# A change to a kernel

A Trainium2 kernel in Tile for eight cores. Each change is traced through the code before it is run; then its result is given, and at the end why.

## The inputs

From the reference program:

~~~python
kernel_name = 'mk_perceiver_d1_seqx_r4_82156e'
~~~

The reference program's inputs, by name, type and shape, before any split over the cores:

~~~text
x: bfloat16 [64, 32, 256]
ctx_1024: bfloat16 [64, 257, 256]
L0_xattn_Wk: bfloat16 [256, 256]
L0_xattn_Wv: bfloat16 [256, 256]
L0_xattn_bv: bfloat16 [256]
L0_xattn_Wq: bfloat16 [256, 256]
L0_xattn_bq: bfloat16 [256]
L0_xattn_Wo: bfloat16 [256, 256]
L0_xattn_bo: bfloat16 [256]
L0_attn_w_qkv: bfloat16 [256, 3072]
L0_attn_w_gate: bfloat16 [256, 1024]
L0_attn_w_out: bfloat16 [1024, 256]
L0_ffn_gate_w: bfloat16 [8, 256]
L0_ffn_w1: bfloat16 [8, 1024, 256]
L0_ffn_w2: bfloat16 [8, 256, 1024]
L0_ffn_w3: bfloat16 [8, 1024, 256]
~~~

## The kernel

This version passes the check below.

~~~python
import numpy as np
import ml_dtypes
from concourse import mybir
from concourse.libnrt import PhysicalAddress
from concourse.replica_groups import get_dma_mask_from_physical, logical_to_physical_core_id
BF = mybir.dt.bfloat16
F32 = mybir.dt.float32
U32 = mybir.dt.uint32
ACT = mybir.ActivationFunctionType
OP = mybir.AluOpType
AX = mybir.AxisListType
GROUPS = [list(range(8))]
ALL = ("core_a", "core_b", "hbm")
EPS = 1e-5
CAP = 128
def input_shard_spec():
    return {
        "x": (ALL, None, None),
        "ctx_1024": (ALL, None, None),
        "L0_ffn_w1": (ALL, None, None),
        "L0_ffn_w2": (ALL, None, None),
        "L0_ffn_w3": (ALL, None, None),
    }
def _constants():
    p = np.arange(128)
    eye = (p[:, None] == p[None, :])
    batch_of = (p[:, None] // 32 == np.arange(4)[None, :])
    causal = (p[:, None] // 32 == p[None, :] // 32) & (p[:, None] <= p[None, :])
    before = p[:, None] < p[None, :]
    slots = np.broadcast_to(np.arange(1, 2 * CAP + 1)[None, :], (128, 2 * CAP))
    experts = np.broadcast_to(np.arange(8)[None, :], (128, 8))
    early = np.concatenate([eye, batch_of], axis=1)
    late = np.concatenate([causal, before, np.ones((128, 128)), slots, experts], axis=1)
    return early.astype(ml_dtypes.bfloat16), late.astype(ml_dtypes.bfloat16)
def kernel(tc, ins, outs):
    nc = tc.nc
    pe, dve, act, pool = nc.tensor, nc.vector, nc.scalar, nc.gpsimd
    out = outs[0]
    early_np, late_np = _constants()
    early_d = nc.inline_tensor(early_np, name="early_consts")
    late_d = nc.inline_tensor(late_np, name="late_consts")
    with tc.sbuf_pool(name="sb", bufs=1) as sb, \
            tc.sbuf_pool(name="wk", bufs=2) as wk, \
            tc.psum_pool(name="ps", bufs=5) as ps, \
            tc.psum_pool(name="pt", bufs=3) as pt, \
            tc.manual_schedule(engines={mybir.EngineType.PE, mybir.EngineType.Activation, mybir.EngineType.DVE}):
        def bank(name):
            return ps.tile([128, 512], F32, name=name, tag="mm")
        def tbank(name):
            return pt.tile([128, 1024], BF, name=name, tag="tp")
        early = sb.tile([128, 132], BF, name="early")
        late = sb.tile([128, 3 * 128 + 2 * CAP + 8], BF, name="late")
        xin = sb.tile([128, 2, 256], BF, name="xin")
        wq = sb.tile([128, 2, 256], BF, name="wq")
        wk_ = sb.tile([128, 2, 256], BF, name="wkx")
        wv = sb.tile([128, 2, 256], BF, name="wv")
        wo = sb.tile([128, 2, 256], BF, name="wo")
        rows = sb.tile([1, 3, 256], BF, name="rows")
        ctx = [sb.tile([128, 4, 2, 256], BF, name=f"ctx{t}") for t in range(2)]
        cl = [sb.tile([4, 256], BF, name=f"cl{t}") for t in range(2)]
        gw = sb.tile([8, 256], BF, name="gw")
        wqkv = [sb.tile([128, 2, 1024], BF, name=f"wqkv{c}") for c in range(3)]
        wgate = sb.tile([128, 2, 1024], BF, name="wgate")
        wout = sb.tile([128, 8, 256], BF, name="wout")
        w1 = sb.tile([128, 8, 256], BF, name="w1")
        w3 = sb.tile([128, 8, 256], BF, name="w3")
        w2 = sb.tile([128, 2, 1024], BF, name="w2")
        def two(ap):
            return ap.rearrange("(a p) d -> p a d", p=128)
        ld = nc.sync.dma_start
        def load_ctx(b, q):
            q(out=ctx[b // 4][:, b % 4], in_=ins["ctx_1024"][b, 0:256, :].rearrange("(k p) d -> p k d", p=128))
        sc = act.dma_start
        ld(out=xin[:], in_=two(ins["x"][:].rearrange("b t d -> (b t) d")))
        sc(out=early[:], in_=early_d[:])
        load_ctx(0, ld)
        load_ctx(1, sc)
        ld(out=wq[:], in_=two(ins["L0_xattn_Wq"][:]))
        sc(out=wk_[:], in_=two(ins["L0_xattn_Wk"][:]))
        ld(out=rows[:, 0, :], in_=ins["L0_xattn_bq"][:].unsqueeze(0))
        load_ctx(2, ld)
        load_ctx(3, ld)
        for t in range(2):
            ld(out=cl[t][:], in_=ins["ctx_1024"][4 * t:4 * t + 4, 256, :])
        for b in range(4, 8):
            load_ctx(b, ld)
        ld(out=wo[:], in_=two(ins["L0_xattn_Wo"][:]))
        ld(out=rows[:, 1, :], in_=ins["L0_xattn_bv"][:].unsqueeze(0))
        ld(out=wv[:], in_=two(ins["L0_xattn_Wv"][:]))
        ld(out=rows[:, 2, :], in_=ins["L0_xattn_bo"][:].unsqueeze(0))
        ld(out=gw[:], in_=ins["L0_ffn_gate_w"][:])
        for c in range(2):
            ld(out=wqkv[c][:], in_=two(ins["L0_attn_w_qkv"][:, 1024 * c:1024 * c + 1024]))
        ld(out=wqkv[2][:], in_=two(ins["L0_attn_w_qkv"][:, 2048:3072]))
        ld(out=wgate[:], in_=two(ins["L0_attn_w_gate"][:]))
        ld(out=late[:], in_=late_d[:])
        ld(out=wout[:], in_=two(ins["L0_attn_w_out"][:]))
        ld(out=w1[:], in_=two(ins["L0_ffn_w1"][0]))
        ld(out=w3[:], in_=two(ins["L0_ffn_w3"][0]))
        ld(out=w2[:], in_=two(ins["L0_ffn_w2"][0]))
        ident = early[:, 0:128]
        batch_of = early[:, 128:132]
        causal = late[:, 0:128]
        before = late[:, 128:256]
        ones = late[:, 256:384]
        slots = late[:, 384:384 + 2 * CAP]
        experts = late[:, 384 + 2 * CAP:]
        causal4 = causal.unsqueeze(1).to_broadcast([128, 4, 128])
        warm = sb.tile([128, 512], BF, name="warm")
        dve.memset(warm[:], 0.0)
        one_row = sb.tile([1, 128], BF, name="one_row")
        dve.memset(one_row[:], 1.0)
        neg_half = sb.tile([128, 1], F32, name="neg_half")
        dve.memset(neg_half[:], -0.5)
        vv = sb.tile([128, 2, 16, 65], BF, name="vv")
        dve.memset(vv[:, :, :, 64:65], 1.0)
        everys = [sb.tile([128, 8, 2, 128], BF, name=f"every{dh}") for dh in range(2)]
        identf = sb.tile([128, 128], F32, name="identf")
        def keep_warm(n, rhs):
            wp = bank("warm_ps")
            for i in range(n):
                pe.matmul(wp[:], warm[:, 0:128], rhs, start=True, stop=True)
        def stats(src, tag):
            mv = sb.tile([128, 2], F32, name=f"mv_{tag}")
            rs = sb.tile([128, 1], F32, name=f"rs_{tag}")
            st = sb.tile([128, 6], F32, name=f"st_{tag}")
            dve.bn_stats(st[:], src)
            dve.bn_aggr(mv[:], st[:])
            dve.tensor_scalar(rs[:], mv[:, 1:2], EPS, None, op0=OP.add)
            pool.tensor_tensor(rs[:], rs[:], neg_half[:], op=OP.pow)
            return mv, rs
        def normalize(dst, src, mv, rs):
            dve.tensor_scalar(dst, src, mv[:, 0:1], rs[:], op0=OP.subtract, op1=OP.mult)
        def transpose_tok(src, dst, tag, copy):
            tb = tbank(f"tb_{tag}")
            for h in range(2):
                pe.transpose(tb[:, h * 128:h * 128 + 128], src[:, h * 128:h * 128 + 128], ident)
            copy(dst, tb[:, 0:256].rearrange("p (h t) -> p h t", h=2))
        amat = sb.tile([128, 2, 256], BF, name="amat")
        mmat = sb.tile([128, 2, 256], BF, name="mmat")
        woT = sb.tile([128, 2, 256], BF, name="woT")
        qb = sb.tile([128, 2], F32, name="qb")
        crow = sb.tile([1, 256], BF, name="crow")
        cb = sb.tile([128, 256], BF, name="cb")
        cols = sb.tile([128, 4], BF, name="cols")
        xc = sb.tile([128, 2, 256], F32, name="xc")
        x1 = sb.tile([128, 2, 256], F32, name="x1")
        x2 = sb.tile([128, 2, 256], F32, name="x2")
        ctxT = [sb.tile([128, 2, 4, 257], BF, name=f"ctxT{t}") for t in range(2)]
        xnT = [sb.tile([128, 2, 128], BF, name=f"xnT{t}") for t in range(2)]
        qT = [sb.tile([128, 2, 128], BF, name=f"qT{t}") for t in range(2)]
        pr = [sb.tile([128, 257], BF, name=f"pr{t}") for t in range(2)]
        pl = [sb.tile([128, 4], BF, name=f"pl{t}") for t in range(2)]
        sm = [sb.tile([128, 1], F32, name=f"sm{t}") for t in range(2)]
        rc = [sb.tile([128, 1], F32, name=f"rc{t}") for t in range(2)]
        pT = [sb.tile([128, 2, 128], BF, name=f"pT{t}") for t in range(2)]
        plT = [sb.tile([4, 128], BF, name=f"plT{t}") for t in range(2)]
        oT = [sb.tile([128, 2, 128], BF, name=f"oT{t}") for t in range(2)]
        def fold_qk():
            amat_ps = bank("amat_ps")
            for dh in range(2):
                for eh in range(2):
                    pe.matmul(amat_ps[:, dh * 256:dh * 256 + 256], wq[:, eh, dh * 128:dh * 128 + 128], wk_[:, eh, :], start=(eh == 0), stop=(eh == 1))
            act.copy(amat[:], amat_ps[:].rearrange("p (a d) -> p a d", a=2))
        def bias_cols(j):
            col_ps = bank(f"col_ps{j}")
            for eh in range(2):
                pe.matmul(col_ps[:, eh:eh + 1], rows[0:1, j, eh * 128:eh * 128 + 128], one_row[0:1, 0:1], start=True, stop=True)
            act.copy(cols[:, 2 * j:2 * j + 2], col_ps[:, 0:2])
        def fold_bq():
            qb_ps = bank("qb_ps")
            for dh in range(2):
                for eh in range(2):
                    pe.matmul(qb_ps[:, dh:dh + 1], wk_[:, eh, dh * 128:dh * 128 + 128], cols[:, eh:eh + 1], start=(eh == 0), stop=(eh == 1))
            act.copy(qb[:], qb_ps[:, 0:2])
        def transpose_wo():
            tb = tbank("woT")
            for eh in range(2):
                for fh in range(2):
                    pe.transpose(tb[:, eh * 256 + fh * 128:eh * 256 + fh * 128 + 128], wo[:, fh, eh * 128:eh * 128 + 128], ident)
            act.copy(woT[:], tb[:, 0:512].rearrange("p (a d) -> p a d", a=2))
        def fold_vo():
            mmat_ps = bank("mmat_ps")
            for dh in range(2):
                for eh in range(2):
                    pe.matmul(mmat_ps[:, dh * 256:dh * 256 + 256], wv[:, eh, dh * 128:dh * 128 + 128], woT[:, eh, :], start=(eh == 0), stop=(eh == 1))
            act.copy(mmat[:], mmat_ps[:].rearrange("p (a d) -> p a d", a=2))
        def fold_bias():
            crow_ps = bank("crow_ps")
            for eh in range(2):
                pe.matmul(crow_ps[0:1, 0:256], cols[:, 2 + eh:3 + eh], woT[:, eh, :], start=(eh == 0), stop=False)
            pe.matmul(crow_ps[0:1, 0:256], one_row[0:1, 0:1], rows[0:1, 2, :], start=False, stop=True)
            act.copy(crow[:], crow_ps[0:1, 0:256])
        def bias_rows():
            cb_ps = bank("cb_ps")
            pe.matmul(cb_ps[:, 0:256], one_row[0:1, :], crow[:], start=True, stop=True)
            act.copy(cb[:], cb_ps[:, 0:256])
            for t in range(2):
                pool.tensor_tensor(xc[:, t], xin[:, t], cb[:], op=OP.add)
        def queries(t):
            q_ps = bank(f"q_ps{t}")
            for oh in range(2):
                for dh in range(2):
                    pe.matmul(q_ps[:, oh * 128:oh * 128 + 128], amat[:, dh, oh * 128:oh * 128 + 128], xnT[t][:, dh, :], start=(dh == 0), stop=(dh == 1))
            for oh in range(2):
                dve.tensor_scalar(qT[t][:, oh, :], q_ps[:, oh * 128:oh * 128 + 128], qb[:, oh:oh + 1], 1.0 / 16.0, op0=OP.add, op1=OP.mult)
        def last_keys():
            tb = tbank("clT")
            for t in range(2):
                for dh in range(2):
                    pe.transpose(tb[:, (t * 2 + dh) * 4:(t * 2 + dh) * 4 + 4], cl[t][:, dh * 128:dh * 128 + 128], ident[0:4, 0:4])
            for t in range(2):
                act.copy(ctxT[t][:, :, :, 256], tb[:, t * 8:t * 8 + 8].rearrange("p (h b) -> p h b", h=2))
        def context(t, b2):
            tb = tbank(f"ctxT{t}{b2}")
            tv = tb[:].rearrange("p (h b k) -> p h b k", h=2, b=2)
            for bi in range(2):
                for kt in range(2):
                    for dh in range(2):
                        pe.transpose(tv[:, dh, bi, kt * 128:kt * 128 + 128], ctx[t][:, 2 * b2 + bi, kt, dh * 128:dh * 128 + 128], ident)
            for dh in range(2):
                eng = dve.tensor_copy if dh == 0 else act.copy
                eng(ctxT[t][:, dh, 2 * b2:2 * b2 + 2, 0:256], tv[:, dh])
        def softmax(t):
            sp = bank(f"s_ps{t}")
            for b in range(4):
                for dh in range(2):
                    pe.matmul(sp[32 * b:32 * b + 32, 0:257], qT[t][:, dh, 32 * b:32 * b + 32], ctxT[t][:, dh, b, :], start=(dh == 0), stop=(dh == 1), tile_position=(0, 32 * b))
            nm = wk.tile([128, 1], F32, name=f"nm{t}", tag=f"nm{t}")
            dve.tensor_reduce(nm[:], sp[:, 0:257], axis=AX.X, op=OP.max, negate=True)
            act.activation(pr[t][:], sp[:, 0:257], ACT.Exp, bias=nm[:], scale=1.0, accum_out=sm[t][:])
        def last_probs(t):
            dve.tensor_tensor(pl[t][:], batch_of, pr[t][:, 256:257].to_broadcast([128, 4]), op=OP.mult)
            dve.reciprocal(rc[t][:], sm[t][:])
        def probs(t):
            tb = tbank(f"pT{t}")
            for kt in range(2):
                pe.transpose(tb[:, kt * 128:kt * 128 + 128], pr[t][:, kt * 128:kt * 128 + 128], ident)
            pe.transpose(tb[0:4, 256:384], pl[t][:], ident)
            dve.tensor_copy(pT[t][:], tb[:, 0:256].rearrange("p (k t) -> p k t", k=2))
            act.copy(plT[t][:], tb[0:4, 256:384])
        def gather(t):
            o_ps = bank(f"o_ps{t}")
            for dh in range(2):
                pe.matmul(o_ps[:, dh * 128:dh * 128 + 128], cl[t][:, dh * 128:dh * 128 + 128], plT[t][:], start=True, stop=False, skip_group_check=True)
                for b in range(4):
                    for kt in range(2):
                        pe.matmul(o_ps[:, dh * 128 + 32 * b:dh * 128 + 32 * b + 32], ctx[t][:, b, kt, dh * 128:dh * 128 + 128], pT[t][:, kt, 32 * b:32 * b + 32], start=False, stop=(kt == 1), skip_group_check=True)
            act.copy(oT[t][:], o_ps[:, 0:256].rearrange("p (h t) -> p h t", h=2))
        def project(t):
            a_ps = bank(f"a_ps{t}")
            for dh in range(2):
                pe.matmul(a_ps[:, 0:256], oT[t][:, dh, :], mmat[:, dh, :], start=(dh == 0), stop=(dh == 1))
            dve.scalar_tensor_tensor(x1[:, t], a_ps[:, 0:256], rc[t][:], xc[:, t], op0=OP.mult, op1=OP.add)
        gg = sb.tile([128, 2, 16, 64], BF, name="gg")
        xbT = [sb.tile([128, 2, 128], BF, name=f"xbT{t}") for t in range(2)]
        qk = [sb.tile([128, 8, 2, 128], BF, name=f"qk{t}") for t in range(2)]
        og = [sb.tile([128, 16, 64], BF, name=f"og{t}") for t in range(2)]
        ogT = [sb.tile([128, 8, 128], BF, name=f"ogT{t}") for t in range(2)]
        ams = {}
        exs = {}
        def features(t, j2):
            f_ps = bank(f"f_ps{t}{j2}")
            for ji in range(2):
                j = 2 * j2 + ji
                for s in range(2):
                    for dh in range(2):
                        pe.matmul(f_ps[:, (2 * ji + s) * 128:(2 * ji + s) * 128 + 128], wqkv[s][:, dh, j * 128:j * 128 + 128], xbT[t][:, dh, :], start=(dh == 0), stop=(dh == 1))
            ex = wk.tile([128, 512], BF, name=f"ex{t}{j2}", tag="ex", bufs=4)
            act.activation(ex[:], f_ps[:], ACT.Exp)
            exs[t, j2] = ex, f_ps
        def elu(t, j2):
            ex, f_ps = exs[t, j2]
            dve.tensor_scalar(ex[:], ex[:], 1.0, None, op0=OP.min)
            dve.scalar_tensor_tensor(qk[t][:, 2 * j2:2 * j2 + 2].rearrange("p j s t -> p (j s t)"), f_ps[:], 1.0, ex[:], op0=OP.add, op1=OP.max)
        def values(t, c):
            v_ps = bank(f"v_ps{t}{c}")
            for dh in range(2):
                pe.matmul(v_ps[:], xbT[t][:, dh, :], wqkv[2][:, dh, 512 * c:512 * c + 512], start=(dh == 0), stop=(dh == 1))
            act.copy(vv[:, t, 8 * c:8 * c + 8, 0:64], v_ps[:].rearrange("p (h d) -> p h d", h=8))
        def gates(t, c):
            g_ps = bank(f"g_ps{t}{c}")
            for dh in range(2):
                pe.matmul(g_ps[:], xbT[t][:, dh, :], wgate[:, dh, 512 * c:512 * c + 512], start=(dh == 0), stop=(dh == 1))
            act.activation(gg[:, t, 8 * c:8 * c + 8, :], g_ps[:].rearrange("p (h d) -> p h d", h=8), ACT.Tanh, scale=0.5)
        def scores(t, g):
            ats = [bank(f"at_ps{t}{g}{q}") for q in range(2)]
            for q in range(2):
                for i in range(4):
                    j = 4 * g + i
                    pe.matmul(ats[q][:, i * 128:i * 128 + 128], qk[t][64 * q:64 * q + 64, j, 1, :], qk[t][64 * q:64 * q + 64, j, 0, :], start=True, stop=True)
                am = wk.tile([128, 4, 128], BF, name=f"am{t}{g}{q}", tag=f"am{q}", bufs=2)
                dve.tensor_tensor(am[:], ats[q][:].rearrange("p (h t) -> p h t", h=4), causal4, op=OP.mult)
                ams[t, g, q] = am
        def mix(t, g):
            ogv = og[t][:].rearrange("p (g i q) d -> p g q i d", g=2, q=2)
            ggv = gg[:, t].rearrange("p (g i q) d -> p g q i d", g=2, q=2)
            nvs = []
            for q in range(2):
                n_ps = bank(f"n_ps{t}{g}{q}")
                nv = n_ps[:, 0:260].rearrange("p (h d) -> p h d", h=4)
                for i in range(4):
                    pe.matmul(nv[:, i, :], ams[t, g, q][:, i, :], vv[:, t, 8 * g + 2 * i + q, :], start=True, stop=True)
                nvs.append(nv)
            for q in range(2):
                nv = nvs[q]
                dn = wk.tile([128, 4], F32, name=f"dn{t}{g}{q}", tag="dn")
                dve.tensor_scalar(dn[:], nv[:, :, 64], 2.0, 2e-6, op0=OP.mult, op1=OP.add)
                og1 = wk.tile([128, 4, 64], BF, name=f"og1{t}{g}{q}", tag="og1")
                dve.scalar_tensor_tensor(og1[:], ggv[:, g, q], 1.0, nv[:, :, 0:64], op0=OP.add, op1=OP.mult)
                rd = wk.tile([128, 4], F32, name=f"rd{t}{g}{q}", tag="rd")
                dve.reciprocal(rd[:], dn[:])
                pool.tensor_tensor(ogv[:, g, q], og1[:], rd[:].unsqueeze(2).to_broadcast([128, 4, 64]), op=OP.mult)
        def flip(t, half):
            ogf = og[t][:].rearrange("p h d -> p (h d)")
            tb = tbank(f"ogT{t}{half}")
            for kt in range(4):
                pe.transpose(tb[:, kt * 128:kt * 128 + 128], ogf[:, (4 * half + kt) * 128:(4 * half + kt) * 128 + 128], ident)
            act.copy(ogT[t][:, 4 * half:4 * half + 4], tb[:, 0:512].rearrange("p (k t) -> p k t", k=4))
        y_ps = {}
        def output(t, half):
            if half == 0:
                y_ps[t] = bank(f"y_ps{t}")
            for kt in range(4 * half, 4 * half + 4):
                pe.matmul(y_ps[t][:, 0:256], ogT[t][:, kt, :], wout[:, kt, :], start=(kt == 0), stop=(kt == 7))
        def residual(t):
            dve.tensor_tensor(x2[:, t], x1[:, t], y_ps[t][:, 0:256], op=OP.add)
        gcT = sb.tile([128, 2, 8], F32, name="gcT")
        def router_weights():
            gsum = sb.tile([8, 1], F32, name="gsum")
            dve.tensor_reduce(gsum[:], gw[:], axis=AX.X, op=OP.add)
            dve.tensor_scalar(gsum[:], gsum[:], 1.0 / 256.0, None, op0=OP.mult)
            gcen = sb.tile([8, 256], F32, name="gcen")
            dve.tensor_scalar(gcen[:], gw[:], gsum[:], None, op0=OP.subtract)
            g_ps = bank("gcT_ps")
            for dh in range(2):
                pe.transpose(g_ps[:, dh * 8:dh * 8 + 8], gcen[:, dh * 128:dh * 128 + 128], identf[0:8, 0:8])
            act.copy(gcT[:], g_ps[:, 0:16].rearrange("p (h e) -> p h e", h=2))
        m8 = sb.tile([128, 2, 8], F32, name="m8")
        i8 = sb.tile([128, 2, 8], U32, name="i8")
        oh = sb.tile([128, 2, 2, 8], F32, name="oh")
        mask = sb.tile([128, 2, 8], BF, name="mask")
        posm = sb.tile([128, 2, 8], F32, name="posm")
        xh = sb.tile([128, 2, 256], BF, name="xh")
        pick = sb.tile([128, 2, 8, CAP], BF, name="pick")
        cstats = {}
        def router_scores(t):
            xt_ps = bank(f"xt_ps{t}")
            for h in range(2):
                pe.transpose(xt_ps[:, h * 128:h * 128 + 128], x2[:, t, h * 128:h * 128 + 128], identf[:])
            rT = wk.tile([128, 2, 128], F32, name=f"rT{t}", tag="rT")
            act.copy(rT[:], xt_ps[:, 0:256].rearrange("p (k t) -> p k t", k=2))
            cstats[t] = stats(x2[:, t], f"c{t}")
            sc_ps = bank(f"sc_ps{t}")
            for h in range(2):
                pe.matmul(sc_ps[:, 0:8], rT[:, h, :], gcT[:, h, :], start=(h == 0), stop=(h == 1))
            dve.max(m8[:, t], sc_ps[:, 0:8])
            dve.max_index(i8[:, t], m8[:, t], sc_ps[:, 0:8])
        def router_slots(t):
            dve.tensor_tensor(oh[:, t], experts.unsqueeze(1).to_broadcast([128, 2, 8]), i8[:, t, 0:2].unsqueeze(2).to_broadcast([128, 2, 8]), op=OP.is_equal)
            dve.tensor_tensor(mask[:, t], oh[:, t, 0], oh[:, t, 1], op=OP.add)
            pos_ps = bank(f"pos_ps{t}")
            if t == 1:
                pe.matmul(pos_ps[:, 0:8], ones, mask[:, 0], start=True, stop=False)
            pe.matmul(pos_ps[:, 0:8], before, mask[:, t], start=(t == 0), stop=True)
            normalize(xh[:, t], x2[:, t], *cstats[t])
            dve.scalar_tensor_tensor(posm[:, t], pos_ps[:, 0:8], 1.0, mask[:, t], op0=OP.add, op1=OP.mult)
        def picks(t, h):
            dve.tensor_tensor(pick[:, t, :, 64 * h:64 * h + 64], slots[:, 64 * h:64 * h + 64].unsqueeze(1).to_broadcast([128, 8, 64]), posm[:, t].unsqueeze(2).to_broadcast([128, 8, 64]), op=OP.is_equal)
        w1T = sb.tile([128, 2, 8, 128], BF, name="w1T")
        w3T = sb.tile([128, 2, 8, 128], BF, name="w3T")
        w2T = sb.tile([128, 8, 256], BF, name="w2T")
        def up_weights(k, dh):
            src, dst = ((w1, w1T), (w3, w3T))[k]
            tb = tbank("wT")
            for ht in range(8):
                pe.transpose(tb[:, ht * 128:ht * 128 + 128], src[:, ht, dh * 128:dh * 128 + 128], ident)
            act.copy(dst[:, dh], tb[:].rearrange("p (a b) -> p a b", a=8))
        def down_weights(dh):
            tb = tbank("w2T")
            for ht in range(8):
                pe.transpose(tb[:, ht * 128:ht * 128 + 128], w2[:, dh, ht * 128:ht * 128 + 128], ident)
            act.copy(w2T[:, :, dh * 128:dh * 128 + 128], tb[:].rearrange("p (a b) -> p a b", a=8))
        start_exp = sb.tile([128, 1], BF, name="start_exp")
        act.activation(start_exp[:], warm[:, 0:1], ACT.Exp)
        keep_warm(7, warm[:])
        ln = {}
        for t in range(2):
            ln[t] = stats(xin[:, t], f"a{t}")
        def ln_in(t):
            xn = sb.tile([128, 256], BF, name=f"xn{t}")
            normalize(xn[:], xin[:, t], *ln[t])
            transpose_tok(xn, xnT[t][:], f"xn{t}", dve.tensor_copy)
        xb = [sb.tile([128, 256], BF, name=f"xb{t}") for t in range(2)]
        def ln_mid(t):
            transpose_tok(xb[t], xbT[t][:], f"xb{t}", dve.tensor_copy)
        ln_in(0)
        context(0, 0)
        fold_qk()
        ln_in(1)
        bias_cols(0)
        fold_bq()
        dve.tensor_copy(identf[:], ident)
        queries(0)
        context(0, 1)
        last_keys()
        softmax(0)
        queries(1)
        context(1, 0)
        last_probs(0)
        transpose_wo()
        context(1, 1)
        probs(0)
        softmax(1)
        bias_cols(1)
        fold_vo()
        fold_bias()
        gather(0)
        last_probs(1)
        probs(1)
        bias_rows()
        project(0)
        ln[0] = stats(x1[:, 0], "b0")
        gather(1)
        normalize(xb[0][:], x1[:, 0], *ln[0])
        project(1)
        ln_mid(0)
        ln[1] = stats(x1[:, 1], "b1")
        features(0, 0)
        features(0, 1)
        elu(0, 0)
        normalize(xb[1][:], x1[:, 1], *ln[1])
        values(0, 0)
        ln_mid(1)
        elu(0, 1)
        features(0, 2)
        features(0, 3)
        scores(0, 0)
        features(1, 0)
        elu(0, 2)
        elu(0, 3)
        gates(0, 0)
        features(1, 1)
        elu(1, 0)
        mix(0, 0)
        elu(1, 1)
        values(1, 0)
        scores(0, 1)
        values(0, 1)
        features(1, 2)
        scores(1, 0)
        gates(0, 1)
        features(1, 3)
        elu(1, 2)
        flip(0, 0)
        mix(0, 1)
        elu(1, 3)
        gates(1, 0)
        output(0, 0)
        mix(1, 0)
        router_weights()
        values(1, 1)
        scores(1, 1)
        gates(1, 1)
        flip(0, 1)
        output(0, 1)
        up_weights(0, 0)
        flip(1, 0)
        mix(1, 1)
        residual(0)
        output(1, 0)
        router_scores(0)
        up_weights(0, 1)
        flip(1, 1)
        router_slots(0)
        output(1, 1)
        residual(1)
        picks(0, 0)
        up_weights(1, 0)
        router_scores(1)
        up_weights(1, 1)
        router_slots(1)
        picks(1, 0)
        recvs = []
        for h in range(2):
            send = sb.tile([128, 8, 2, 64], BF, name=f"send{h}")
            recv = sb.tile([128, 8, 2, 64], BF, name=f"recv{h}")
            for dh in range(2):
                d_ps = bank(f"d_ps{h}{dh}")
                for t in range(2):
                    pe.matmul(d_ps[:], xh[:, t, dh * 128:dh * 128 + 128], pick[:, t, :, 64 * h:64 * h + 64], start=(t == 0), stop=(t == 1))
                eng = dve.tensor_copy if dh == 0 else act.copy
                eng(send[:, :, dh, :], d_ps[:].rearrange("p (e c) -> p e c", e=8))
            sendf = send[:].rearrange("p e h c -> p e (h c)")
            recvf = recv[:].rearrange("p e h c -> p e (h c)")
            with tc.collective(replica_groups=GROUPS, shared_outs=[recvf], sems=1, stream=f"disp{h}") as cc:
                inc = cc.remote_dma_broadcast_einops(recvf, sendf, remote_sem=cc.sems[0], rearrange="R p S f -> S p R f")
                cc.wait_inc(cc.sems[0], inc, acquire=[recvf])
            recvs.append(recv)
            if h == 0:
                picks(0, 1)
                picks(1, 1)
        wt = sb.tile([128, 2, 4], F32, name="wt")
        comb = sb.tile([128, 2, 8], F32, name="comb")
        dve.tensor_tensor(wt[:, :, 0], m8[:, :, 1], m8[:, :, 0], op=OP.subtract)
        for t in range(2):
            dve.tensor_tensor(wt[:, t, 0:1], wt[:, t, 0:1], cstats[t][1][:], op=OP.mult)
        act.activation(wt[:, :, 1], wt[:, :, 0], ACT.Exp)
        down_weights(0)
        silu_ready = sb.tile([128, 1], F32, name="silu_ready")
        act.activation(silu_ready[:], wt[:, 0, 1:2], ACT.Silu)
        dve.tensor_scalar(wt[:, :, 0], wt[:, :, 1], 1.0, None, op0=OP.add)
        dve.reciprocal(wt[:, :, 2], wt[:, :, 0])
        dve.tensor_tensor(wt[:, :, 3], wt[:, :, 2], wt[:, :, 1], op=OP.mult)
        dve.tensor_tensor(oh[:], oh[:], wt[:, :, 2:4].unsqueeze(3).to_broadcast([128, 2, 2, 8]), op=OP.mult)
        dve.tensor_tensor(comb[:], oh[:, :, 0], oh[:, :, 1], op=OP.add)
        keep_warm(4, pick[:, 1, 0:4, :])
        pwT = sb.tile([CAP, 8, 2, 128], BF, name="pwT")
        pw = sb.tile([128, 2, 8, CAP], BF, name="pw")
        def weigh(t, g):
            dve.tensor_tensor(pw[:, t, 4 * g:4 * g + 4], pick[:, t, 4 * g:4 * g + 4], comb[:, t, 4 * g:4 * g + 4].unsqueeze(2).to_broadcast([128, 4, CAP]), op=OP.mult)
        def scatter_weights(t):
            tb = tbank(f"pwT{t}")
            for e in range(8):
                pe.transpose(tb[:, e * 128:e * 128 + 128], pw[:, t, e], ident)
            act.copy(pwT[:, :, t, :], tb[:].rearrange("p (e t) -> p e t", e=8))
        for dh in range(2):
            dve.memset(everys[dh][:], 0.0)
        hT = sb.tile([128, 8, 8, CAP], BF, name="hT")
        for half in range(2):
            for ht in range(8):
                h1 = bank(f"h1{half}{ht}")
                h3 = bank(f"h3{half}{ht}")
                for wT, hp in ((w1T, h1), (w3T, h3)):
                    for dh in range(2):
                        pe.matmul(hp[:], wT[:, dh, ht, :], recvs[half][:, :, dh, :], start=(dh == 0), stop=(dh == 1))
                sl = wk.tile([128, 512], BF, name=f"sl{half}{ht}", tag="sl", bufs=3)
                act.activation(sl[:], h1[:], ACT.Silu)
                dve.tensor_tensor(hT[:, ht, :, 64 * half:64 * half + 64], sl[:].rearrange("p (r c) -> p r c", r=8), h3[:].rearrange("p (r c) -> p r c", r=8), op=OP.mult)
                if half == 0 and ht in (2, 3, 4, 5):
                    weigh((ht - 2) // 2, ht % 2)
                if half == 0 and ht == 4:
                    down_weights(1)
                if half == 0 and ht == 7:
                    scatter_weights(0)
                if half == 1 and ht == 0:
                    scatter_weights(1)
        yrecvs = []
        ysends = []
        for dh in range(2):
            ysend = sb.tile([CAP, 8, 128], BF, name=f"ysend{dh}")
            yrecv = sb.tile([CAP, 8, 128], BF, name=f"yrecv{dh}")
            yrecvs.append(yrecv)
            for r4 in range(2):
                yp = bank(f"yp{dh}{r4}")
                for r in range(4 * r4, 4 * r4 + 4):
                    for ht in range(8):
                        pe.matmul(yp[:, (r % 4) * 128:(r % 4) * 128 + 128], hT[:, ht, r, :], w2T[:, ht, dh * 128:dh * 128 + 128], start=(ht == 0), stop=(ht == 7))
                for j in range(2):
                    eng = dve.tensor_copy if j == 0 else act.copy
                    eng(ysend[:, 4 * r4 + 2 * j:4 * r4 + 2 * j + 2], yp[:, j * 256:j * 256 + 256].rearrange("p (r d) -> p r d", r=2))
            with tc.collective(replica_groups=GROUPS, shared_outs=[yrecv[:]], sems=1, stream=f"back{dh}") as cc:
                inc = cc.remote_dma_broadcast_einops(yrecv[:], ysend[:], remote_sem=cc.sems[0], rearrange="R p S f -> S p R f")
                cc.wait_inc(cc.sems[0], inc, acquire=[yrecv[:]])
        ov = out[:].rearrange("b q d -> (b q) d").rearrange("(r t p) d -> p r t d", r=8, t=2)
        for dh in range(2):
            if dh == 1:
                keep_warm(6, ysend[:, 4:8, :])
            res = sb.tile([128, 2, 128], BF, name=f"res{dh}")
            every = everys[dh]
            for t in range(2):
                r_ps = bank(f"r_ps{t}{dh}")
                for e in range(8):
                    pe.matmul(r_ps[:, 0:128], pwT[:, e, t, :], yrecvs[dh][:, e, :], start=(e == 0), stop=(e == 7))
                dve.tensor_tensor(res[:, t, :], x2[:, t, dh * 128:dh * 128 + 128], r_ps[:, 0:128], op=OP.add)
            nc.scalar.dma_start(out=ov[:, 0, :, dh * 128:dh * 128 + 128], in_=res[:])
            with tc.collective(replica_groups=GROUPS, shared_outs=[every[:]], sems=1, stream=f"rows{dh}") as cc:
                for arm in tc.SwitchCoreId([mybir.EngineType.Pool], n=512):
                    rank = arm.logical % 8
                    root = arm.logical - rank
                    arrivals = 0
                    for r in range(1, 8):
                        src = logical_to_physical_core_id(root + r, arm.node_id_4)
                        dst = logical_to_physical_core_id(root, arm.node_id_4)
                        engines = get_dma_mask_from_physical(src, dst)
                        arrivals += bin(engines).count("1")
                        if r == rank:
                            pa = PhysicalAddress.from_phys(dst)
                            cc.remote_dma(every[:, rank], res[:], remote_sem=cc.sems[0], pid=pa.pnc, routing_id=pa.rid, dma_engine_mask=engines)
                    if rank == 0:
                        cc.wait_entry_barrier(synchronizes=[every[:]])
                        cc.wait_inc(cc.sems[0], arrivals, acquire=[every[:]])
            for t in range(2):
                nc.sync.dma_start(out=ov[:, 1:8, t, dh * 128:dh * 128 + 128], in_=every[:, 1:8, t, :])
~~~

## The check

Each version is built for the chip and then run in the instruction-level simulator with its race detector on. The run must end, and the outputs must be finite and agree with the reference within bounds. A version can fail by a data race, a semaphore race, a deadlock, NaN or inf, wrong values, a read of memory that it has not written, or a refusal by the build. The simulator fills memory that was never written with NaN and refuses most reads of bytes that still belong to an earlier tile. Tile gives a tile its slot at its first write; tiles of one tag take their slots in the order in which the code first writes them, while other ready work may be reordered; a deadlock over slots is found when the kernel is built.

## Change 1, to the kernel above

~~~diff
--- before.py
+++ after.py
@@ -82,12 +82,12 @@
         load_ctx(3, ld)
         for t in range(2):
             ld(out=cl[t][:], in_=ins["ctx_1024"][4 * t:4 * t + 4, 256, :])
-        for b in range(4, 8):
-            load_ctx(b, ld)
         ld(out=wo[:], in_=two(ins["L0_xattn_Wo"][:]))
         ld(out=rows[:, 1, :], in_=ins["L0_xattn_bv"][:].unsqueeze(0))
         ld(out=wv[:], in_=two(ins["L0_xattn_Wv"][:]))
         ld(out=rows[:, 2, :], in_=ins["L0_xattn_bo"][:].unsqueeze(0))
+        for b in range(4, 8):
+            load_ctx(b, ld)
         ld(out=gw[:], in_=ins["L0_ffn_gate_w"][:])
         for c in range(2):
             ld(out=wqkv[c][:], in_=two(ins["L0_attn_w_qkv"][:, 1024 * c:1024 * c + 1024]))
@@ -126,8 +126,7 @@
             st = sb.tile([128, 6], F32, name=f"st_{tag}")
             dve.bn_stats(st[:], src)
             dve.bn_aggr(mv[:], st[:])
-            dve.tensor_scalar(rs[:], mv[:, 1:2], EPS, None, op0=OP.add)
-            pool.tensor_tensor(rs[:], rs[:], neg_half[:], op=OP.pow)
+            pool.scalar_tensor_tensor(rs[:], mv[:, 1:2], EPS, neg_half[:], op0=OP.add, op1=OP.pow)
             return mv, rs
         def normalize(dst, src, mv, rs):
             dve.tensor_scalar(dst, src, mv[:, 0:1], rs[:], op0=OP.subtract, op1=OP.mult)
@@ -178,7 +177,7 @@
             for eh in range(2):
                 for fh in range(2):
                     pe.transpose(tb[:, eh * 256 + fh * 128:eh * 256 + fh * 128 + 128], wo[:, fh, eh * 128:eh * 128 + 128], ident)
-            act.copy(woT[:], tb[:, 0:512].rearrange("p (a d) -> p a d", a=2))
+            dve.tensor_copy(woT[:], tb[:, 0:512].rearrange("p (a d) -> p a d", a=2))
         def fold_vo():
             mmat_ps = bank("mmat_ps")
             for dh in range(2):
@@ -211,16 +210,13 @@
                     pe.transpose(tb[:, (t * 2 + dh) * 4:(t * 2 + dh) * 4 + 4], cl[t][:, dh * 128:dh * 128 + 128], ident[0:4, 0:4])
             for t in range(2):
                 act.copy(ctxT[t][:, :, :, 256], tb[:, t * 8:t * 8 + 8].rearrange("p (h b) -> p h b", h=2))
-        def context(t, b2):
-            tb = tbank(f"ctxT{t}{b2}")
-            tv = tb[:].rearrange("p (h b k) -> p h b k", h=2, b=2)
-            for bi in range(2):
-                for kt in range(2):
-                    for dh in range(2):
-                        pe.transpose(tv[:, dh, bi, kt * 128:kt * 128 + 128], ctx[t][:, 2 * b2 + bi, kt, dh * 128:dh * 128 + 128], ident)
-            for dh in range(2):
-                eng = dve.tensor_copy if dh == 0 else act.copy
-                eng(ctxT[t][:, dh, 2 * b2:2 * b2 + 2, 0:256], tv[:, dh])
+        def context(t, b, eng):
+            tb = tbank(f"ctxT{t}{b}")
+            tv = tb[:, 0:512].rearrange("p (h k) -> p h k", h=2)
+            for kt in range(2):
+                for dh in range(2):
+                    pe.transpose(tv[:, dh, kt * 128:kt * 128 + 128], ctx[t][:, b, kt, dh * 128:dh * 128 + 128], ident)
+            eng(ctxT[t][:, :, b, 0:256], tv)
         def softmax(t):
             sp = bank(f"s_ps{t}")
             for b in range(4):
@@ -259,6 +255,7 @@
         ogT = [sb.tile([128, 8, 128], BF, name=f"ogT{t}") for t in range(2)]
         ams = {}
         exs = {}
+        atss = {}
         def features(t, j2):
             f_ps = bank(f"f_ps{t}{j2}")
             for ji in range(2):
@@ -269,9 +266,11 @@
             ex = wk.tile([128, 512], BF, name=f"ex{t}{j2}", tag="ex", bufs=4)
             act.activation(ex[:], f_ps[:], ACT.Exp)
             exs[t, j2] = ex, f_ps
+        def clamp(t, j2, eng):
+            ex, f_ps = exs[t, j2]
+            eng.tensor_scalar(ex[:], ex[:], 1.0, None, op0=OP.min)
         def elu(t, j2):
             ex, f_ps = exs[t, j2]
-            dve.tensor_scalar(ex[:], ex[:], 1.0, None, op0=OP.min)
             dve.scalar_tensor_tensor(qk[t][:, 2 * j2:2 * j2 + 2].rearrange("p j s t -> p (j s t)"), f_ps[:], 1.0, ex[:], op0=OP.add, op1=OP.max)
         def values(t, c):
             v_ps = bank(f"v_ps{t}{c}")
@@ -289,8 +288,11 @@
                 for i in range(4):
                     j = 4 * g + i
                     pe.matmul(ats[q][:, i * 128:i * 128 + 128], qk[t][64 * q:64 * q + 64, j, 1, :], qk[t][64 * q:64 * q + 64, j, 0, :], start=True, stop=True)
+            atss[t, g] = ats
+        def mask_scores(t, g):
+            for q in range(2):
                 am = wk.tile([128, 4, 128], BF, name=f"am{t}{g}{q}", tag=f"am{q}", bufs=2)
-                dve.tensor_tensor(am[:], ats[q][:].rearrange("p (h t) -> p h t", h=4), causal4, op=OP.mult)
+                dve.tensor_tensor(am[:], atss[t, g][q][:].rearrange("p (h t) -> p h t", h=4), causal4, op=OP.mult)
                 ams[t, g, q] = am
         def mix(t, g):
             ogv = og[t][:].rearrange("p (g i q) d -> p g q i d", g=2, q=2)
@@ -310,7 +312,8 @@
                 dve.scalar_tensor_tensor(og1[:], ggv[:, g, q], 1.0, nv[:, :, 0:64], op0=OP.add, op1=OP.mult)
                 rd = wk.tile([128, 4], F32, name=f"rd{t}{g}{q}", tag="rd")
                 dve.reciprocal(rd[:], dn[:])
-                pool.tensor_tensor(ogv[:, g, q], og1[:], rd[:].unsqueeze(2).to_broadcast([128, 4, 64]), op=OP.mult)
+                eng = dve if (t, g, q) == (1, 1, 1) else pool
+                eng.tensor_tensor(ogv[:, g, q], og1[:], rd[:].unsqueeze(2).to_broadcast([128, 4, 64]), op=OP.mult)
         def flip(t, half):
             ogf = og[t][:].rearrange("p h d -> p (h d)")
             tb = tbank(f"ogT{t}{half}")
@@ -326,12 +329,13 @@
         def residual(t):
             dve.tensor_tensor(x2[:, t], x1[:, t], y_ps[t][:, 0:256], op=OP.add)
         gcT = sb.tile([128, 2, 8], F32, name="gcT")
-        def router_weights():
+        gcen = sb.tile([8, 256], F32, name="gcen")
+        def centre_router():
             gsum = sb.tile([8, 1], F32, name="gsum")
             dve.tensor_reduce(gsum[:], gw[:], axis=AX.X, op=OP.add)
             dve.tensor_scalar(gsum[:], gsum[:], 1.0 / 256.0, None, op0=OP.mult)
-            gcen = sb.tile([8, 256], F32, name="gcen")
             dve.tensor_scalar(gcen[:], gw[:], gsum[:], None, op0=OP.subtract)
+        def router_weights():
             g_ps = bank("gcT_ps")
             for dh in range(2):
                 pe.transpose(g_ps[:, dh * 8:dh * 8 + 8], gcen[:, dh * 128:dh * 128 + 128], identf[0:8, 0:8])
@@ -394,89 +398,107 @@
         xb = [sb.tile([128, 256], BF, name=f"xb{t}") for t in range(2)]
         def ln_mid(t):
             transpose_tok(xb[t], xbT[t][:], f"xb{t}", dve.tensor_copy)
+        dc, ac = dve.tensor_copy, act.copy
         ln_in(0)
-        context(0, 0)
+        context(0, 0, ac)
+        context(0, 1, dc)
         fold_qk()
-        ln_in(1)
         bias_cols(0)
         fold_bq()
+        queries(0)
+        context(0, 2, dc)
+        context(0, 3, ac)
+        last_keys()
         dve.tensor_copy(identf[:], ident)
-        queries(0)
-        context(0, 1)
-        last_keys()
         softmax(0)
+        bias_cols(1)
+        transpose_wo()
+        ln_in(1)
+        fold_vo()
+        last_probs(0)
+        probs(0)
         queries(1)
-        context(1, 0)
-        last_probs(0)
-        transpose_wo()
-        context(1, 1)
-        probs(0)
-        softmax(1)
-        bias_cols(1)
-        fold_vo()
         fold_bias()
         gather(0)
+        context(1, 0, dc)
+        context(1, 1, dc)
+        bias_rows()
+        centre_router()
+        project(0)
+        ln[0] = stats(x1[:, 0], "b0")
+        context(1, 2, ac)
+        context(1, 3, dc)
+        softmax(1)
+        normalize(xb[0][:], x1[:, 0], *ln[0])
+        ln_mid(0)
         last_probs(1)
         probs(1)
-        bias_rows()
-        project(0)
-        ln[0] = stats(x1[:, 0], "b0")
+        features(0, 0)
+        clamp(0, 0, dve)
+        elu(0, 0)
         gather(1)
-        normalize(xb[0][:], x1[:, 0], *ln[0])
+        features(0, 1)
+        clamp(0, 1, dve)
+        elu(0, 1)
         project(1)
-        ln_mid(0)
         ln[1] = stats(x1[:, 1], "b1")
-        features(0, 0)
-        features(0, 1)
-        elu(0, 0)
+        values(0, 0)
+        features(0, 2)
+        clamp(0, 2, pool)
+        scores(0, 0)
+        mask_scores(0, 0)
         normalize(xb[1][:], x1[:, 1], *ln[1])
-        values(0, 0)
+        features(0, 3)
+        clamp(0, 3, dve)
         ln_mid(1)
-        elu(0, 1)
-        features(0, 2)
-        features(0, 3)
-        scores(0, 0)
+        elu(0, 2)
+        gates(0, 0)
+        elu(0, 3)
         features(1, 0)
-        elu(0, 2)
-        elu(0, 3)
-        gates(0, 0)
+        clamp(1, 0, dve)
+        mix(0, 0)
+        elu(1, 0)
         features(1, 1)
-        elu(1, 0)
-        mix(0, 0)
+        clamp(1, 1, pool)
+        scores(0, 1)
+        mask_scores(0, 1)
+        values(0, 1)
+        values(1, 0)
         elu(1, 1)
-        values(1, 0)
-        scores(0, 1)
-        values(0, 1)
+        gates(0, 1)
         features(1, 2)
+        clamp(1, 2, dve)
+        up_weights(0, 0)
+        mix(0, 1)
         scores(1, 0)
-        gates(0, 1)
+        elu(1, 2)
+        mask_scores(1, 0)
         features(1, 3)
-        elu(1, 2)
+        clamp(1, 3, dve)
         flip(0, 0)
-        mix(0, 1)
+        gates(1, 0)
         elu(1, 3)
-        gates(1, 0)
         output(0, 0)
         mix(1, 0)
+        scores(1, 1)
+        mask_scores(1, 1)
+        values(1, 1)
+        up_weights(0, 1)
+        flip(0, 1)
+        gates(1, 1)
+        output(0, 1)
+        residual(0)
+        mix(1, 1)
         router_weights()
-        values(1, 1)
-        scores(1, 1)
-        gates(1, 1)
-        flip(0, 1)
-        output(0, 1)
-        up_weights(0, 0)
         flip(1, 0)
-        mix(1, 1)
-        residual(0)
         output(1, 0)
         router_scores(0)
-        up_weights(0, 1)
         flip(1, 1)
         router_slots(0)
+        up_weights(1, 0)
         output(1, 1)
         residual(1)
         picks(0, 0)
-        up_weights(1, 0)
         router_scores(1)
         up_weights(1, 1)
         router_slots(1)
@@ -556,9 +578,8 @@
                 for r in range(4 * r4, 4 * r4 + 4):
                     for ht in range(8):
                         pe.matmul(yp[:, (r % 4) * 128:(r % 4) * 128 + 128], hT[:, ht, r, :], w2T[:, ht, dh * 128:dh * 128 + 128], start=(ht == 0), stop=(ht == 7))
-                for j in range(2):
-                    eng = dve.tensor_copy if j == 0 else act.copy
-                    eng(ysend[:, 4 * r4 + 2 * j:4 * r4 + 2 * j + 2], yp[:, j * 256:j * 256 + 256].rearrange("p (r d) -> p r d", r=2))
+                eng = act.copy if r4 == 0 else dve.tensor_copy
+                eng(ysend[:, 4 * r4:4 * r4 + 4], yp[:].rearrange("p (r d) -> p r d", r=4))
             with tc.collective(replica_groups=GROUPS, shared_outs=[yrecv[:]], sems=1, stream=f"back{dh}") as cc:
                 inc = cc.remote_dma_broadcast_einops(yrecv[:], ysend[:], remote_sem=cc.sems[0], rearrange="R p S f -> S p R f")
                 cc.wait_inc(cc.sems[0], inc, acquire=[yrecv[:]])
~~~

### Trace

1. The hunks in order.
 - Loads: the four `load_ctx(b, ld)` for b = 4..7 now follow `wo`, `bv`, `wv`, `bo` on the sync queue.
 - `stats`: a DVE add and a Pool pow become one `pool.scalar_tensor_tensor` into `rs`.
 - `transpose_wo`: its evacuation moves from ACT to DVE.
 - `context`: one batch per call; tag "tp", columns 0:512.
 - `clamp` is split from `elu`, on DVE or Pool, over `ex` tiles.
 - `mask_scores` is split from `scores`; `atss` keeps the two "mm" banks.
 - `mix`: the last multiply for (1, 1, 1) runs on DVE.
 - `centre_router` is split from `router_weights`; `gcen` is hoisted.
 - The call list is reordered.
 - `ysend`: one copy per `yp` bank instead of two.

2. Loads. Could a consumer read ctx 4..7 early? `context(1, b, ...)` and `gather(1)` read `ctx[1]`, a tile written by those DMAs, and Tile derives the waits from the accesses. All the loads precede every consumer in code, so each read has its writer.

3. `stats`. Old: rs = var + 1e-5, then rs = rs pow -0.5. New: `pool.scalar_tensor_tensor(rs[:], mv[:, 1:2], EPS, neg_half[:], op0=OP.add, op1=OP.pow)`, which is (var + EPS) pow -0.5. The operand order agrees with `project`, where (a_ps · rc) + xc has the same form. Operands are [128, 1] F32 in SBUF, so the PSUM rule for GpSimd is not touched. `neg_half` was set by a DVE memset before the first call, and `mv` by `bn_aggr`. Is this instruction form available on GpSimd? The Trainium skill does not say for this form; pow on that engine is already used on the same data as a tensor_tensor. Each core works on its own partitions of every operand, so no cross-core read arises. A small build risk remains open.

4. `transpose_wo` on DVE. A [128, 2, 256] bf16 PSUM read into SBUF is legal for VectorE. `fold_vo` and `fold_bias` come later in the list. Closed.

5. `context`. `tv` is `tb[:, 0:512]` as p h k with k = 256. Trips: kt 0, dh 0 writes 0:128; kt 0, dh 1 writes 256:384; kt 1, dh 0 writes 128:256; kt 1, dh 1 writes 384:512. All 512 columns are written, and the copy reads exactly those, [128, 2, 256] to `ctxT[t][:, :, b, 0:256]`. The calls cover (0, 0..3) and (1, 0..3); column 256 for all b comes from `last_keys()` before `softmax(0)`. Every element read by the score matmul, 0:257, is thus written. `dc` and `ac` are bound before the first call. One reader engine per bank leaves no reader collision.

6. `clamp`. Does any `elu` miss its clamp? Calls: (0,0) dve, (0,1) dve, (0,2) pool, (0,3) dve, (1,0) dve, (1,1) pool, (1,2) dve, (1,3) dve; eight, each after its `features` and before its `elu`. The Pool form has bf16 SBUF in and out with an immediate, so no PSUM operand. ACT write, Pool in-place, DVE read on `ex` are tracked by Tile. The tag "ex" has 4 slots: at most `ex02` and `ex03` are live together. Closed.

7. Data order in the middle.
 - `scores(0, 0)` reads j 0..3: `elu(0, 0)` and `elu(0, 1)` precede. `scores(0, 1)` reads j 4..7: `elu(0, 2)`, `elu(0, 3)` precede.
 - `scores(1, 0)`: `elu(1, 0)`, `elu(1, 1)` precede; `elu(1, 2)` coming after it is j 4, 5 and not needed. `scores(1, 1)`: `elu(1, 2)`, `elu(1, 3)` precede.
 - `mix(0, 0)` has `values(0, 0)`, `gates(0, 0)`, `mask_scores(0, 0)`; `mix(0, 1)` has `values(0, 1)`, `gates(0, 1)`, `mask_scores(0, 1)`; `mix(1, 0)` has `values(1, 0)`, `gates(1, 0)`, `mask_scores(1, 0)`; `mix(1, 1)` has `values(1, 1)`, `gates(1, 1)`, `mask_scores(1, 1)`. All precede.
 - Every `flip(t, g)` follows `mix(t, g)`, and every `output` follows its `flip`.

8. Slots of "mm", five banks. Could live tiles with later readers block PE in its fixed order? At `scores(0, 0)`: f02 plus two ats, three. At `features(0, 3)`: ats masked already in code, f02 and f03. At `mix(0, 0)`: f10 plus two n_ps, three. At `scores(0, 1)`: f11 plus two. The following `values(0, 1)` and `values(1, 0)` hold f11 plus one at a time. At `mix(0, 1)`: f12 plus two. At `scores(1, 0)`: f12 plus two; `elu(1, 2)` and `mask_scores(1, 0)` free them before f13. From `output(0, 0)` y_ps0 stays: `mix(1, 0)` makes three, `scores(1, 1)` three, then one at a time to `residual(0)`. y_ps1 with xt, sc or pos gives two or three. Never above three that await later code, so no cycle of slots forms.

9. Other tags. "tp", three banks: each tile's copies follow its transposes inside the function. "am0" and "am1", two slots: am(0,0) ends at `mix(0, 0)` before `mask_scores(0, 1)`, and the later pairs alternate the same way. Nothing waits on a later instruction of its own engine.

10. Attention prologue. `queries(0)` follows `fold_qk`, `fold_bq`, `ln_in(0)`. `ln_in(1)` reads `ln[1]` from "a1" and runs before `ln[1] = stats(x1[:, 1], "b1")`. `queries(1)` follows `ln_in(1)`. `bias_cols(1)` and `transpose_wo` precede `fold_bias`; `bias_rows` precedes `project(0)`. `probs(1)` follows `last_probs(1)`, and `gather(1)` follows `probs(1)`. `features(1, 0)` follows `ln_mid(1)`. Each has its writer.

11. Router. `centre_router` writes the hoisted `gcen` before `router_weights` reads it; `identf` is copied before `softmax(0)`; `gcT` is written before `router_scores(0)`. All four `up_weights` pairs are called, (0,0), (0,1), (1,0), (1,1), so `w1T` and `w3T` are full before the expert loop. `cstats` and `router_slots(0)` precede `picks(0, 0)`.

12. `mix` on DVE for (1, 1, 1): bf16 `og1` times broadcast F32 `rd`, written to bf16 `ogv`, all SBUF from partition 0, so the skill's clause about inputs starting in different quadrants does not apply. The arithmetic is that of the Pool form.

13. `ysend`. `yp` is 512 columns as r = 4, d = 128, copied to `ysend[:, 4 * r4:4 * r4 + 4]`; r4 = 0 gives 0:4 and r4 = 1 gives 4:8, all written before the send. The accumulation groups in the bank run one after another on PE as earlier, each closed before the next starts.

14. Weighing. No semaphore, collective or DMA count changes, no region loses its writer, and slots stay below the limit. The riskiest new access is Pool's `scalar_tensor_tensor` with pow, whose SBUF-only F32 operands and unchanged arithmetic speak for it. The forecast is a pass, with the residual doubt on the build.

Verdict before the run: it passes the check (chance of passing: 88 in 100).

### Result

The version was refused by the build.

~~~text
ValueError: I-235: Engine Pool is invalid for TensorScalarPtr instruction. Must be DVE. A scalar_tensor_tensor runs only on the Vector engine (DVE), and the compiler refuses the program. Use nc.vector.scalar_tensor_tensor
~~~

## Trying a fix

The build refuses a `scalar_tensor_tensor` issued on Pool: I-235 says that this instruction must run on DVE. Step 3 of the trace left that availability open, while its arithmetic was right. The only such call is the new line in `stats`, `pool.scalar_tensor_tensor(rs[:], mv[:, 1:2], EPS, neg_half[:], op0=OP.add, op1=OP.pow)`; the other `scalar_tensor_tensor` calls, in `project`, `elu`, `mix` and `router_slots`, are on `dve`. The change set out to take the EPS add off DVE. A repair that keeps this aim has to supply (var + EPS) pow -0.5 on Pool without this form. An immediate `pool.tensor_scalar` add followed by the earlier `pool.tensor_tensor` pow does so. Moving the fused form to DVE would put the pow on an engine that the change kept it off.

~~~diff
--- before.py
+++ after.py
@@ -127,5 +127,6 @@
             dve.bn_stats(st[:], src)
             dve.bn_aggr(mv[:], st[:])
-            pool.scalar_tensor_tensor(rs[:], mv[:, 1:2], EPS, neg_half[:], op0=OP.add, op1=OP.pow)
+            pool.tensor_scalar(rs[:], mv[:, 1:2], EPS, None, op0=OP.add)
+            pool.tensor_tensor(rs[:], rs[:], neg_half[:], op=OP.pow)
             return mv, rs
         def normalize(dst, src, mv, rs):
~~~

The refused form is gone, and the pow is the one that built before. Both instructions use F32 SBUF operands starting at partition 0, so each Q7 core reads only what it wrote itself. The new risk is `pool.tensor_scalar` with an immediate, which `clamp` needs as well; the message does not name it. No tile or bank is added. A fault in the reordered call list could still have been hidden, but the data order and the five "mm" banks trace clean. Chance of passing: 88 in 100.

The patched version passed the check.

The run confirms that the build accepts the Pool add and pow, and that the whole version passes; the patched version was not run on a chip. The patch cures the fault and gives up the single fused instruction. The forecast's "each Q7 core reads only what it wrote itself" is false: `mv` and `neg_half` are written by DVE, and Tile orders those reads.

## Why change 1 failed

The rule that decides the case comes from the build: `scalar_tensor_tensor` is accepted on DVE and not on Pool, whatever its operands are. Their dtype, shape and SBUF placement play no part. Before the change these lines were protected by being split: a `tensor_scalar` add on DVE, then a Pool `tensor_tensor` pow, each a form that its engine accepts.

On a chip. The build refuses this version, so no program exists and nothing reaches a chip.

The trace in hindsight. Step 3 found the line and asked "Is this instruction form available on GpSimd?", then answered that "pow on that engine is already used on the same data as a tensor_tensor". That shows the op pow is accepted in a `tensor_tensor`; it says nothing of the engine for a `scalar_tensor_tensor`. Step 14 named the same access as the riskiest and argued for it from "SBUF-only F32 operands and unchanged arithmetic", which are not the property in doubt. Both steps rightly left a doubt on the build open, but weighed it as small.

The printed code gave a hint: every `scalar_tensor_tensor` of the passing kernel is on `dve`, and every `pool` compute call there is a `tensor_tensor`. The rule itself is in no line of the kernel, so only knowledge of the builder's engine list would have made the refusal certain.

The Pool `clamp` of step 6, likewise a new instruction on that engine, is kept in the patched version, which passed; the patch uses the same `tensor_scalar` form with an immediate. The data order of step 7 and the bank count of step 8 agree with that pass, though no run tested those hunks alone.

To carry over. When a change fuses two instructions or moves work to another engine, check that the engine accepts that exact instruction, apart from whether it accepts the ALU op, dtype and memory; `scalar_tensor_tensor` is accepted only on DVE, by the build message.
